# A change to a kernel

A Trainium2 kernel in raw Bass. Each change is traced through the code before it is run; then its result is given, and at the end why.

## The inputs

From the reference program:

~~~python
kernel_name = 'mk_perceiver_d4_seqx_r8_3ca508'
~~~

The reference program's inputs, by name, type and shape:

~~~text
x: float32 [1, 128, 512]
ctx_4096: float32 [1, 2048, 512]
mask_BxSxS2_ff0: float32 [1, 128, 2048]
mask_SxS2_bk0: bool [128, 2048]
mask_1x1xSxS2_ff0: float32 [1, 1, 128, 2048]
L0_xattn_wq: float32 [512, 4096]
L0_xattn_wk: float32 [512, 1024]
L0_xattn_wv: float32 [512, 1024]
L0_xattn_wo: float32 [4096, 512]
L0_attn_Wq: float32 [512, 512]
L0_attn_bq: float32 [512]
L0_attn_Wk: float32 [512, 512]
L0_attn_bk: float32 [512]
L0_attn_Wv: float32 [512, 512]
L0_attn_bv: float32 [512]
L0_attn_Wo: float32 [512, 512]
L0_attn_bo: float32 [512]
L0_ffn_weight: float32 [512, 512]
L0_ffn_bias: float32 [512]
L0_ffn_lora_A: float32 [3, 16, 512]
L0_ffn_lora_B: float32 [3, 512, 16]
L0_ffn_lora_start_indices: int32 [4]
L1_xattn_Wq_w: float32 [512, 512]
L1_xattn_Wq_b: float32 [512]
L1_xattn_Wk_w: float32 [512, 512]
L1_xattn_Wk_b: float32 [512]
L1_xattn_fn_w: float32 [512]
L1_xattn_qn_w: float32 [512]
L1_xattn_kn_w: float32 [512]
L1_attn_q_a_w: float32 [512, 192]
L1_attn_q_a_norm_w: float32 [192]
L1_attn_q_b_w: float32 [192, 6144]
L1_attn_kv_a_w: float32 [512, 128]
L1_attn_kv_a_norm_w: float32 [64]
L1_attn_kv_b_w: float32 [64, 8192]
L1_attn_o_w: float32 [4096, 512]
L1_attn_idx_wq_w: float32 [512, 2048]
L1_attn_idx_wk_w: float32 [512, 128]
L1_attn_idx_weights_w: float32 [512, 16]
L1_ffn_gate_w: float32 [8, 512]
L1_ffn_base_w: float32 [512, 512]
L1_ffn_base_b: float32 [512]
L1_ffn_lora_A: float32 [8, 16, 512]
L1_ffn_lora_B: float32 [8, 512, 16]
L2_xattn_w_q: float32 [512, 512]
L2_xattn_w_k: float32 [128, 512]
L2_xattn_w_v: float32 [128, 512]
L2_xattn_w_out: float32 [512, 512]
L2_attn_w_qa: float32 [512, 192]
L2_attn_g_qa: float32 [192]
L2_attn_w_qb: float32 [192, 6144]
L2_attn_w_kva: float32 [512, 128]
L2_attn_g_kva: float32 [64]
L2_attn_w_kvb: float32 [64, 8192]
L2_attn_w_o: float32 [4096, 512]
L2_ffn_W_org: float32 [512, 512]
L2_ffn_lora_down: float32 [8, 512, 64]
L2_ffn_lora_up: float32 [8, 64, 512]
L2_ffn_lora_keys: float32 [8, 128]
L2_ffn_Wq: float32 [128, 512]
L3_xattn_q_proj_w: float32 [4096, 512]
L3_xattn_k_proj_w: float32 [1024, 512]
L3_xattn_v_proj_w: float32 [1024, 512]
L3_xattn_o_proj_w: float32 [512, 4096]
L3_xattn_q_norm_w: float32 [128]
L3_xattn_k_norm_w: float32 [128]
L3_attn_Wqkv: float32 [512, 384]
L3_attn_bqkv: float32 [384]
L3_attn_Wo: float32 [128, 512]
L3_attn_bo: float32 [512]
L3_ffn_codebooks: float32 [32, 32, 16]
L3_ffn_bias: float32 [512]
L3_ffn_ln_weight: float32 [32]
L3_ffn_codes: int32 [32, 512]
L3_ffn_centroids: int32 [32, 32]
~~~

## The kernel

This version passes the check below. Parts that the changes do not touch are left out, as marked.

~~~python
from contextlib import ExitStack
import numpy as np
import concourse.bass as bass
from concourse import mybir
from concourse.alu_op_type import AluOpType as ALU
ACT = mybir.ActivationFunctionType
AX = mybir.AxisListType
F32 = mybir.dt.float32
F32R = mybir.dt.float32r
I32 = mybir.dt.int32
U8 = mybir.dt.uint8
P = 128
# ... lines 13 to 15 left out
KT = SK // P
# ... lines 17 to 19 left out
NG = 8
# ... lines 21 to 76 left out
        self.bank = [ctx.enter_context(nc.psum_tensor(f"bank{i}", [P, 512], F32)) for i in range(8)]
# ... lines 78 to 94 left out
        self.core, self.name = core, name
# ... lines 96 to 116 left out
        self.core, self.bank = core, bank
# ... lines 118 to 129 left out
        core, steps = self.core, Steps(dve, self.own)
# ... lines 131 to 155 left out
def rotary_cross_attention(core, name, wkq, wv, wo, mask, ctx_t, rotary):
# ... lines 157 to 163 left out
    with Stage(core, name) as st:
# ... lines 165 to 262 left out
        q_bank, wo_bank, rinv_bank, out_bank = core.bank[0], core.bank[1], core.bank[2], core.bank[7]
# ... lines 264 to 268 left out
        with nc.Block() as block:
# ... lines 270 to 335 left out
            def _(pe):
# ... lines 337 to 369 left out
                def group(g, first=False, last=False):
# ... lines 371 to 411 left out
                    def weigh(kt):
# ... lines 413 to 415 left out
                        three_passes(out_bank[:], (v_hi[:, kt, :], v_lo[:, kt, :]),
# ... lines 417 to 447 left out
            def _(act):
                norm.scalar(act)
                def split_values(half):
                    act.wait_ge(w_v_in, half * 16 + 16)
                    act.activation(wv_split[half][0], by_chunk, ACT.Copy).then_inc(wv_hi_kept, 1)
                def split_context(n):
                    act.wait_ge(ctx_in[n], 16)
                    act.activation(ctx_hi[:, :, chunk(n)], s_sb[:, :, chunk(n)], ACT.Copy).then_inc(ctx_hi_kept, 1)
                def keep_tile(i):
# ... lines 457 to 459 left out
                    act.activation(v_tile[i % 4], ring_bank(i)[:].rearrange("p (g d) -> p g d", g=HG),
                                   ACT.Copy).then_inc(tile_kept, 1)
                def split_w(g):
                    act.wait_ge(w_k_in, g * 16 + 16)
                    act.activation(w_hi[:], w_k[:], ACT.Copy).then_inc(w_hi_kept, 1)
                def swap_q(g):
                    act.wait_ge(q_proj, g + 1)
                    act.activation(aux[64:128, 0, :], q_bank[0:64, :], ACT.Copy)
                    act.activation(aux[0:64, 0, :], q_bank[64:128, :], ACT.Copy).then_inc(q_swapped, 1)
                def keep_q_hi(g):
                    act.wait_ge(q_raw_ready, g + 1)
                    act.activation(q_hi[:], q_raw, ACT.Copy).then_inc(q_hi_kept, 1)
# ... lines 472 to 491 left out
                def group(g, first=False, last=False):
                    def swap(n):
# ... lines 494 to 496 left out
                        act.activation(aux[64:128, n % 2, :], ring_bank(n)[0:64, :], ACT.Copy)
                        act.activation(aux[0:64, n % 2, :], ring_bank(n)[64:128, :], ACT.Copy).then_inc(k_swapped, 1)
                    def keep_hi(n):
                        act.wait_ge(raw_ready, g * NC + n + 1)
                        act.activation(k_hi[:, chunk(n)], raw[:, n, :], ACT.Copy).then_inc(k_hi_kept, 1)
# ... lines 502 to 509 left out
                    for n in range(4):
                        at = slice(4 * n, 4 * n + 4)
                        act.activation(v_hi[:, at, :], v_raw[:, at, :], ACT.Copy).then_inc(v_hi_kept, 1)
# ... lines 513 to 516 left out
                    for kt in range(KT):
# ... lines 518 to 520 left out
                        act.activation(p_hi[:, kt % 4, :], ring_bank(kt)[:], ACT.Copy).then_inc(p_hi_kept, 1)
# ... lines 522 to 531 left out
                    act.activation(rinv, rinv_bank[:], ACT.Copy).then_inc(rinv_kept, 1)
# ... lines 533 to 537 left out
            def _(dve):
# ... lines 539 to 572 left out
                def group(g, first=False, last=False):
# ... lines 574 to 621 left out
                    dve.tensor_tensor(o_t, out_bank[:], rinv, ALU.mult).then_inc(o_ready, 1)
# ... lines 623 to 628 left out
class ContextValues:
# ... lines 630 to 633 left out
        self.core, self.a = core, a
# ... lines 635 to 648 left out
    def tensor(self, pe, i, bank, part=0, parts=1):
# ... lines 650 to 659 left out
    def scalar(self, act, i, bank):
# ... lines 661 to 663 left out
        act.activation(self.tile[:, i % 2, :], bank[:], ACT.Copy).then_inc(self.kept, 1)
# ... lines 665 to 670 left out
def normed_cross_attention(core, name, wkq, wv, wo, mask, ctx_t, norm_cols):
# ... lines 672 to 677 left out
    with Stage(core, name) as st:
# ... lines 679 to 784 left out
        q_bank, wo_bank, rinv_bank, out_bank = core.bank[0], core.bank[1], core.bank[2], core.bank[7]
        ring_bank = lambda n: core.bank[3 + n % 4]
        bits = lambda t: t.bitcast(F32)
        with nc.Block() as block:
# ... lines 789 to 844 left out
            def _(pe):
# ... lines 846 to 886 left out
                def group(g, first=False, last=False):
                    def sum_squares(n):
# ... lines 889 to 891 left out
                        elif not first:
                            pe.wait_ge(o_ready, g)
                        pe.matmul(out_bank[:], core.ones_r[:], aux_hi[n % 2][:], start=True, stop=False)
                        pe.matmul(out_bank[:], core.ones_r[:], aux_lo[n % 2][:], start=False,
# ... lines 896 to 942 left out
                    def weigh(kt):
# ... lines 944 to 947 left out
                        three_passes(out_bank[:], (v_hi[:, kt, :], v_lo[:, kt, :]),
# ... lines 949 to 983 left out
            def _(act):
                norm.scalar(act)
                def split_w(g):
                    act.wait_ge(w_k_in, g * 16 + 16)
                    act.activation(w_hi[:], w_k[:], ACT.Copy).then_inc(w_hi_kept, 1)
# ... lines 989 to 998 left out
                def keep_q_hi(g):
                    act.wait_ge(q_raw_ready, g + 1)
                    act.activation(q_hi[:], q_raw[:], ACT.Copy).then_inc(q_hi_kept, 1)
                act.wait_ge(w_v_in, 16)
                act.activation(wv_hi, w_v[:], ACT.Copy).then_inc(wv_hi_kept, 1)
                def split_context(n):
                    act.wait_ge(ctx_in[n], 16)
                    act.activation(ctx_hi[:, :, chunk(n)], s_sb[:, :, chunk(n)], ACT.Copy).then_inc(ctx_hi_kept, 1)
                def keep_tile(i):
# ... lines 1008 to 1010 left out
                    act.activation(v_tile[i % 4], ring_bank(i)[:].rearrange("p (g d) -> p g d", g=HG),
                                   ACT.Copy).then_inc(tile_kept, 1)
# ... lines 1013 to 1030 left out
                def group(g, first=False, last=False):
# ... lines 1032 to 1038 left out
                    def root(n):
                        act.wait_ge(sumsq_ready, g * NC + n + 1)
                        act.activation(rms[:, n, :], out_bank[:], ACT.Ln, bias=core.eps5[:]).then_inc(rms_read, 1)
                        act.wait_ge(rms_read, g * NC + n + 1)
                        act.activation(rms[:, n, :], rms[:, n, :], ACT.Exp, scale=-0.5).then_inc(rms_ready, 1)
                    def keep_hi(n):
                        act.wait_ge(raw_ready, g * NC + n + 1)
                        act.activation(k_hi[:, chunk(n)], raw[:, n, :], ACT.Copy).then_inc(k_hi_kept, 1)
# ... lines 1047 to 1061 left out
                    for n in range(4):
                        at = slice(4 * n, 4 * n + 4)
                        act.activation(v_hi[:, at, :], v_raw[:, at, :], ACT.Copy).then_inc(v_hi_kept, 1)
# ... lines 1065 to 1068 left out
                    for kt in range(KT):
# ... lines 1070 to 1072 left out
                        act.activation(p_hi[:, kt % 4, :], ring_bank(kt)[:], ACT.Copy).then_inc(p_hi_kept, 1)
# ... lines 1074 to 1087 left out
                    act.activation(rinv[:], rinv_bank[:], ACT.Copy).then_inc(rinv_kept, 1)
# ... lines 1089 to 1093 left out
            def _(dve):
# ... lines 1095 to 1125 left out
                def group(g, first=False, last=False):
# ... lines 1127 to 1185 left out
                    dve.tensor_tensor(o_t[:], out_bank[:], rinv[:], ALU.mult).then_inc(o_ready, 1)
# ... lines 1187 to 1192 left out
class ContextKeys:
    def __init__(self, core, a):
        self.core, self.a = core, a
# ... lines 1196 to 1274 left out
    def scalar(self, act, kt):
# ... lines 1276 to 1289 left out
        if 1 <= kt <= KT:
            act.wait_ge(self.rstd_k_ready, kt)
            act.activation(self.raw[:, (kt - 1) % 4, :], self.raw[:, (kt - 1) % 4, :], ACT.Copy,
                           scale=self.rstd_k[:, kt - 1:kt]).then_inc(self.scaled, 1)
        if kt >= 3:
            act.wait_ge(self.turned, kt - 2)
            act.activation(self.k_t[:, kt - 3, :, :], self.core.bank[7][:].rearrange("p (c k) -> p c k", c=CT),
                           ACT.Copy).then_inc(self.kept, 1)
# ... lines 1298 to 1354 left out
        core.keys = keys = ContextKeys(core, a)
        core.values = values = ContextValues(core, a)
# ... lines 1357 to 1519 left out
def adapter_ffn(core, name, w_in_dram, rows, up_dram, adapters, rank, gate=False, starts=None,
                clamp_iota=None):
# ... lines 1522 to 1735 left out
class CodebookWeights:
    N = 32
    BG = 8
    def __init__(self, core, a):
        self.core, self.a = core, a
# ... lines 1741 to 1743 left out
        self.entry = st.sb("entry", [P, 1])
# ... lines 1745 to 1749 left out
    def issue(self, sp):
        sp.dma_start(self.codes[:], self.a["L3f_codes"]).then_inc(self.loaded, 16)
        sp.dma_start(self.entry[:], self.a["L3f_entry"]).then_inc(self.loaded, 16)
# ... lines 1753 to 1755 left out
    def mark(self, pool):
        pool.wait_ge(self.loaded, 48)
        for j in range(self.BG):
            pool.tensor_scalar(self.hot[:, j, :], self.codes[:, j, :], self.entry[:], None,
# ... lines 1760 to 1771 left out
    def scalar(self, act, t):
        act.wait_ge(self.w_ready, t + 1)
        act.activation(self.w_t[:, t, 0:D], self.core.bank[6][:], ACT.Copy)
        act.activation(self.w_t[:, t, D:], self.core.bank[7][:, 0:self.N], ACT.Copy).then_inc(self.w_copied, 1)
# ... lines 1776 to 1791 left out
        core.codebook = codebook = CodebookWeights(core, a)
# ... lines 1793 to 1971 left out
def feature_cross_attention(core, name, a):
    nc = core.nc
    with Stage(core, name) as st:
# ... lines 1975 to 2021 left out
        with nc.Block() as block:
# ... lines 2023 to 2069 left out
            def _(act):
# ... lines 2071 to 2084 left out
                for j in range(0, NC, 2):
                    act.wait_ge(p_turned, j + 1)
                    for kt in range(4 * j, 4 * j + 4):
                        act.activation(p_t[:, kt, :], core.bank[j][:, (kt % 4) * P:(kt % 4 + 1) * P],
                                       ACT.Copy, scale=rstd_f[:, kt:kt + 1]).then_inc(p_t_act, 1)
# ... lines 2090 to 2120 left out
    core.keys = None
def narrow_cross_attention(core, name, w_dram, w_out, mask_u8, ident_4, head_rows, ctx_t):
    nc = core.nc
    E = 16
    VW = 64
    LAG = 5
    MASKED = -float(2.0 ** 100)
    DVE_TILES = (2, 6, 10, 15)
    DVE_ROUNDS = (2, 6)
    LEAD = 5
    with Stage(core, name) as st:
        w = st.sb("w", [P, CT, 2 * P + D])
        w_o = st.sb("w_o", [P, CT, D])
        mask_b = st.sb("mask_b", [P, SK], U8)
        ident_in = st.sb("ident_in", [P, HG * P])
        heads_sb = st.sb("heads", [64, HG * P])
        w_in = st.sem("w_in")
        mask_in = st.sem("mask_in")
        def issue(sp):
            sp.dma_start(w[:], w_dram).then_inc(w_in, 16)
            sp.dma_start(mask_b[:], mask_u8).then_inc(mask_in, 16)
            sp.dma_start(ident_in[:], ident_4).then_inc(mask_in, 16)
            sp.dma_start(heads_sb[:], head_rows).then_inc(mask_in, 16)
            sp.dma_start(w_o[:], w_out).then_inc(w_in, 16)
        following = yield issue
        load_context = core.hold_context()
        norm = LayerNorm(core, st, core.bank[0])
        mask_sb = st.sb("mask", [P, SK], F32R)
        idents = st.sb("idents", [P, HG * P], F32R)
        ident_r = st.sb("ident_r", [P, P], F32R)
        max_rows = [st.sb(f"max_rows{b}", [P, P], F32R) for b in range(2)]
        k_hi = st.sb("k_hi", [P, SK], F32R)
        k_lo = st.sb("k_lo", [P, SK], F32R)
        q_hi = st.sb("q_hi", [P, HG * P], F32R)
        q_lo = st.sb("q_lo", [P, HG * P], F32R)
        v_hi = st.sb("v_hi", [P, KT, P], F32R)
        v_lo = st.sb("v_lo", [P, KT, P], F32R)
        k_st = [st.sb(f"k_st{b}", [P, SK], F32R) for b in range(2)]
        k_first = [st.sb(f"k_first{b}", [P, SK], F32R) for b in range(2)]
        q_st = [st.sb(f"q_st{b}", [P, HG * P], F32R) for b in range(2)]
        v_st = [st.sb(f"v_st{b}", [P, (KT + 1) * VW], F32R) for b in range(2)]
        junk = st.sb("junk", [P, 2, 512])
        part_max = [st.sb(f"part_max{b}", [P, HG, NC]) for b in range(2)]
        neg_max = st.sb("neg_max", [P, HG])
        o_st = [st.sb(f"o_st{b}", [VW, HG * P]) for b in range(2)]
        o_parts = st.sb("o_parts", [P, 3, HG * P])
        e_t = st.sb("e_t", [P, 4, HG * P])
        ctx = core.ctx_t
        core.drop_context()
        p_hi = st.sb("p_hi", [P, 8, HG * P], F32R)
        p_lo = st.sb("p_lo", [P, 8, HG * P], F32R)
        st.drop("ln_xn")
        st.drop("mask_b")
        q_sc = [st.sb(f"q_sc{b}", [P, HG * P], F32R) for b in range(2)]
        st.drop("w")
        k_st.append(st.sb("k_st2", [P, SK], F32R))
        context_in = st.sem("context_in")
        stacks_blank = st.sem("stacks_blank")
        mask_ready = st.sem("mask_ready")
        k_proj = st.sem("k_proj")
        q_proj = st.sem("q_proj")
        v_proj = st.sem("v_proj")
        hi_kept = st.sem("hi_kept")
        lo_kept = st.sem("lo_kept")
        k_in = [st.sem(f"k_in{b}") for b in range(3)]
        k_first_in = [st.sem(f"k_first_in{b}") for b in range(2)]
        keys_blank = st.sem("keys_blank")
        mask_moved = st.sem("mask_moved")
        mask_copied = st.sem("mask_copied")
        q_sc_in = [st.sem(f"q_sc_in{b}") for b in range(2)]
        v_kept = st.sem("v_kept")
        s_ready = st.sem("s_ready")
        s_seen = st.sem("s_seen")
        s_read = st.sem("s_read")
        max_ready = st.sem("max_ready")
        max_low = st.sem("max_low")
        round_dve = st.sem("round_dve")
        m_ready = st.sem("m_ready")
        m_kept = st.sem("m_kept")
        st_ready = st.sem("st_ready")
        exp_done = st.sem("exp_done")
        hi_ready = st.sem("hi_ready")
        low_pool = st.sem("low_pool")
        low_dve = st.sem("low_dve")
        pv_done = st.sem("pv_done")
        o_kept = st.sem("o_kept")
        o_in = [st.sem(f"o_in{b}") for b in range(2)]
        own = st.sem("own")
        o_scaled = st.sem("o_scaled")
# ... lines 2210 to 2218 stand in the diff
            return second + ([divmod(u, 16)] if 32 <= u < NG * 16 else [])
        bits = lambda t: t.bitcast(F32)
        by_pool = lambda t: t % KT not in DVE_TILES
        by_act = lambda t: t % KT not in DVE_ROUNDS
        rounded = lambda t: sum(by_act(i) for i in range(t + 1))
        pool_count = lambda t: sum(by_pool(i) for i in range(t))
        dve_count = lambda t: t - pool_count(t)
        by_half = lambda t: t.rearrange("p (a h q) -> p a h q", a=2, h=HG)
        by_head = lambda t: t.rearrange("p (h a q) -> p a h q", a=2, h=HG)
        e_of = lambda t: e_t[:, pool_count(t) % 4, :] if by_pool(t) else st_bank(t)[:]
        with nc.Block() as block:
            @block.gpsimd
            def _(pool):
                core.clear_stale(pool)
                for b in range(2):
                    pool.memset(bits(k_st[b][:]), 1.0).then_inc(keys_blank, 1)
                for b in range(2):
                    pool.memset(bits(k_first[b][:]), 1.0).then_inc(keys_blank, 1)
                for b in range(2):
                    pool.memset(bits(max_rows[b][:, 0:48]), 0.0)
                    pool.memset(bits(max_rows[b][:, 48 + 2 * HG:P]), 0.0)
                pool.tensor_tensor(ident_r[:], core.ident[:], core.ones[:], ALU.mult)
                for b in range(2):
                    pool.memset(bits(v_st[b][:]), 1.0)
                pool.wait_ge(mask_ready, 1)
                pool.wait_ge(norm.ready, 1)
                pool.memset(bits(q_sc[0][:]), 0.0)
                pool.memset(bits(q_sc[1][:]), 0.0).then_inc(stacks_blank, 1)
                def keep_max_low(g):
                    rows = max_rows[g % 2]
                    pool.wait_ge(max_ready, g * 2 + 2)
                    pool.tensor_tensor(rows[:, 48 + HG:48 + 2 * HG], neg_max[:], bits(rows[:, 48:48 + HG]),
                                       ALU.subtract).then_inc(max_low, 1)
                keep_max_low(0)
                pool.wait_ge(v_proj, 4)
                pool.memset(bits(k_st[2][:]), 1.0).then_inc(stacks_blank, 1)
                for t in range(NG * KT):
                    if t % KT == 10 and t // KT + 1 < NG:
                        keep_max_low(t // KT + 1)
                    if by_pool(t):
                        pool.wait_ge(hi_ready, rounded(t))
                        pool.tensor_tensor(p_lo[:, t % 8, :], e_of(t), bits(p_hi[:, t % 8, :]),
                                           ALU.subtract).then_inc(low_pool, 1)
            @block.sync
            def _(sp):
                if load_context:
                    sp.dma_start(ctx[:], ctx_t).then_inc(context_in, 16)
                def load_k(g, to, loaded):
                    for i, k in enumerate((k_hi, k_lo, k_hi)):
                        sp.dma_start(bits(to[i * E:(i + 1) * E, :]),
                                     bits(k[g * E:(g + 1) * E, :])).then_inc(loaded, 16)
                def load_q(g):
                    for i, q in enumerate((q_hi, q_hi, q_lo)):
                        sp.dma_start(bits(q_sc[g % 2][i * E:(i + 1) * E, :]),
                                     bits(q[g * E:(g + 1) * E, :])).then_inc(q_sc_in[g % 2], 16)
                def load_output(g):
                    sp.wait_ge(o_kept, g + 1)
                    for i in range(3):
                        sp.dma_start(o_parts[g * E:(g + 1) * E, i, :],
                                     o_st[g % 2][i * E:(i + 1) * E, :]).then_inc(o_in[g % 2], 16)
                sp.wait_ge(stacks_blank, 1)
                sp.wait_ge(hi_kept, NC)
                sp.wait_ge(lo_kept, NC)
                load_k(0, k_st[0], k_in[0])
                sp.wait_ge(hi_kept, NC + 1)
                sp.wait_ge(lo_kept, NC + 1)
                load_q(0)
                load_k(0, k_first[0], k_first_in[0])
                load_k(1, k_st[1], k_in[1])
                load_q(1)
                load_k(1, k_first[1], k_first_in[1])
                following(sp)
                sp.wait_ge(stacks_blank, 2)
                load_k(2, k_st[2], k_in[2])
                sp.wait_ge(m_ready, 1)
                load_q(2)
                for g in range(NG):
                    sp.wait_ge(st_ready, (g + 1) * KT)
                    if g + 3 < NG:
                        load_k(g + 3, k_st[g % 3], k_in[g % 3])
                        load_q(g + 3)
                    if g + 2 < NG:
                        load_k(g + 2, k_first[g % 2], k_first_in[g % 2])
                    if g > 0:
                        load_output(g - 1)
                load_output(NG - 1)
            @block.tensor
            def _(pe):
                pe.wait_ge(w_in, 32)
                if load_context:
                    pe.wait_ge(context_in, 16)
                for n in range(NC):
                    for c in range(CT):
                        mm = pe.matmul(k_bank(n)[:], w[:, c, 0:P], ctx[:, c, n * 512:(n + 1) * 512],
                                       start=(c == 0), stop=(c == CT - 1))
                    mm.then_inc(k_proj, 1)
                norm.tensor(pe)
                for h in range(HG):
                    for c in range(CT):
                        mm = pe.matmul(core.bank[5][:, h * P:(h + 1) * P],
                                       w[:, c, 2 * P + h * P:2 * P + (h + 1) * P], core.xn_t[:, c, :],
                                       start=(c == 0), stop=(c == CT - 1))
                mm.then_inc(q_proj, 1)
                def project_v(n, j):
                    if n == 3 and j == 0:
                        pe.wait_ge(lo_kept, 1)
                    kt = 4 * n + j
                    for c in range(CT):
                        mm = pe.matmul(v_bank(n)[:, j * P:(j + 1) * P], ctx[:, c, kt * P:(kt + 1) * P],
                                       w[:, c, P:2 * P], start=(c == 0), stop=(c == CT - 1))
                    if j == 3:
                        mm.then_inc(v_proj, 1)
                def score(g, n):
                    h, c = n // NC, n % NC
                    if n == 0 and g < 3:
                        pe.wait_ge(mask_copied, 4 + g // 2)
                    if n == 0:
                        pe.wait_ge(k_in[g % 3], 48 * (g // 3 + 1))
                        pe.wait_ge(q_sc_in[g % 2], 48 * (g // 2 + 1))
                    if g > 0 or n >= 2:
# ... lines 2339 to 2357 stand in the diff
                    for a, k in enumerate((k_first[g % 2], k_st[g % 3])):
                        half = slice(a * 256, (a + 1) * 256)
                        mm = pe.matmul(st_bank(t)[:, half], k[:, j * P:(j + 1) * P], q_st[g % 2][:, half],
                                       start=True, stop=True)
                    mm.then_inc(st_ready, 1)
                def weigh(t):
                    g, j = t // KT, t % KT
                    if by_pool(t):
                        pe.wait_ge(low_pool, pool_count(t + 1))
                    else:
# ... lines 2368 to 2377 stand in the diff
                    for j in range(4):
                        project_v(n, j)
                pe.wait_ge(lo_kept, NC + 1)
                pe.wait_ge(stacks_blank, 1)
                for n in range(16):
                    score(0, n)
                    if n % 2:
                        project_v(2 + n // 8, n // 2 % 4)
                pe.wait_ge(lo_kept, NC + 2)
                stack_queries(0)
                pe.wait_ge(lo_kept, 2 * NC + 1)
                pe.wait_ge(mask_moved, 2)
                for t in range(NG * KT + LAG):
                    g, j = t // KT, t % KT
                    if g < NG:
                        turned_score(g, j)
                    for of, n in scores_at(t):
                        score(of, n)
                    if g + 1 < NG and j == 13:
                        stack_queries(g + 1)
                    if t >= LAG:
                        weigh(t - LAG)
                norm.keep_clock(pe, 24)
                for h in range(HG):
                    pe.wait_ge(o_scaled, h + 1)
                    mm = pe.matmul(core.bank[1][:], o_parts[:, 0, h * P:(h + 1) * P], w_o[:, h, :], start=(h == 0),
                                   stop=(h == HG - 1))
                mm.then_inc(out_ready, 1)
            @block.scalar
            def _(act):
                norm.scalar(act)
                act.wait_ge(mask_ready, 1)
                act.wait_ge(keys_blank, 4)
                for b in range(2):
                    act.activation(k_first[b][64:128, :], bits(mask_sb[0:64, :]), ACT.Copy).then_inc(mask_moved, 1)
                for n in range(NC):
                    act.wait_ge(k_proj, n + 1)
                    act.activation(k_hi[:, n * 512:(n + 1) * 512], k_bank(n)[:], ACT.Copy).then_inc(hi_kept, 1)
                act.wait_ge(q_proj, 1)
                act.activation(q_hi[:], core.bank[5][:], ACT.Copy, scale=float(E ** -0.5)).then_inc(hi_kept, 1)
                for n in range(4):
                    act.wait_ge(v_proj, n + 1)
                    act.activation(v_hi[:, 4 * n:4 * n + 4, :], v_bank(n)[:].rearrange("p (k d) -> p k d", k=4),
                                   ACT.Copy).then_inc(hi_kept, 1)
                act.wait_ge(stacks_blank, 1)
                def keep_output(g):
# ... lines 2424 to 2430 stand in the diff
                        act.wait_ge(low_pool, pool_count(t) - 3)
                    act.activation(e_of(t), st_bank(t)[:], ACT.Exp).then_inc(exp_done, 1)
                def round_p(t):
                    if not by_act(t):
                        return
                    act.wait_ge(exp_done, t + 1)
                    if t >= 8:
                        act.wait_ge(pv_done, t - 7)
                    act.activation(p_hi[:, t % 8, :], e_of(t), ACT.Copy).then_inc(hi_ready, 1)
                for t in range(NG * KT):
                    g, j = t // KT, t % KT
                    exponential(t)
                    if t > 0:
                        round_p(t - 1)
                    if j == LAG + 1 and g > 0:
                        keep_output(g - 1)
                round_p(NG * KT - 1)
                keep_output(NG - 1)
            @block.vector
            def _(dve):
                dve.wait_ge(mask_in, 48)
                dve.tensor_scalar(mask_sb[:], mask_b[:], 1.0, -MASKED, ALU.subtract, ALU.mult).then_inc(mask_ready, 1)
                def copy_mask(b):
                    dve.tensor_copy(k_st[b][64:128, :], bits(mask_sb[64:128, :])).then_inc(mask_copied, 1)
                def fill_stacks():
                    dve.wait_ge(keys_blank, 2)
                    dve.wait_ge(mask_ready, 1)
                    copy_mask(0)
                    copy_mask(1)
                    for b in range(2):
                        dve.tensor_copy(q_st[b][64:128, :].rearrange("p (n q) -> p n q", n=2 * HG),
                                        core.ident[64:128, 64:128].unsqueeze(1).to_broadcast([64, 2 * HG, 64])
                                        ).then_inc(mask_copied, 1)
                norm.vector(dve, fill_stacks)
                for n in range(NC):
                    dve.wait_ge(hi_kept, n + 1)
                    at = slice(n * 512, (n + 1) * 512)
                    dve.tensor_tensor(k_lo[:, at], k_bank(n)[:], bits(k_hi[:, at]), ALU.subtract).then_inc(lo_kept, 1)
                dve.wait_ge(hi_kept, NC + 1)
                dve.scalar_tensor_tensor(q_lo[:], core.bank[5][:], float(E ** -0.5), bits(q_hi[:]), ALU.mult,
                                         ALU.subtract).then_inc(lo_kept, 1)
                dve.tensor_copy(idents[:], ident_in[:]).then_inc(mask_ready, 1)
                dve.wait_ge(mask_ready, 2)
                def split_v(n):
                    dve.wait_ge(hi_kept, NC + 2 + n)
                    at = slice(4 * n, 4 * n + 4)
                    dve.tensor_tensor(v_lo[:, at, :], v_bank(n)[:].rearrange("p (k d) -> p k d", k=4),
                                      bits(v_hi[:, at, :]), ALU.subtract).then_inc(lo_kept, 1)
                def take_max(g, n):
                    h, c = n // NC, n % NC
                    dve.wait_ge(s_ready, g * 16 + n + 1)
                    dve.sem_inc(s_seen, 1)
                    if g > 0 or n >= 2:
                        dve.wait_ge(s_read, g * 16 + n - 1)
                        dve.sem_inc(s_seen, 1)
                    dve.tensor_tensor_reduce(junk[:, n % 2, :], s_bank(n)[:], bits(mask_sb[:, c * 512:(c + 1) * 512]), 1.0,
                                             LOWEST, ALU.add, ALU.max, part_max[g % 2][:, h, c:c + 1]).then_inc(s_read, 1)
                def take_row_max(g):
                    dve.wait_ge(s_read, g * 16 + 16)
                    dve.tensor_reduce(max_rows[g % 2][:, 48:48 + HG], part_max[g % 2][:], AX.X, ALU.max,
                                      negate=True).then_inc(max_ready, 1)
                    if g > 0:
                        dve.wait_ge(max_low, g)
# ... lines 2494 to 2500 stand in the diff
                        dve.wait_ge(pv_done, (g - 1) * KT)
                    to = v_st[g % 2][:, 0:KT * VW].rearrange("p (k d) -> p k d", d=VW)
                    for half, v in enumerate((v_hi, v_lo)):
                        copy = dve.tensor_copy(to[:, :, half * E:(half + 1) * E], bits(v[:, :, g * E:(g + 1) * E]))
                    copy.then_inc(v_kept, 1)
                def low_half(t):
                    if 0 <= t < NG * KT and not by_pool(t):
                        if by_act(t):
                            dve.wait_ge(hi_ready, rounded(t))
                        else:
                            dve.wait_ge(exp_done, t + 1)
                            if t >= 8:
                                dve.wait_ge(pv_done, t - 7)
                            dve.tensor_copy(p_hi[:, t % 8, :], e_of(t)).then_inc(round_dve, 1)
                            dve.wait_ge(round_dve, t + 1 - rounded(t))
                        dve.tensor_tensor(p_lo[:, t % 8, :], e_of(t), bits(p_hi[:, t % 8, :]),
                                          ALU.subtract).then_inc(low_dve, 1)
                split_v(0)
                split_v(1)
                for n in range(16):
                    take_max(0, n)
                    if n == 10:
                        split_v(2)
                take_row_max(0)
                split_v(3)
                keep_queries(0)
                dve.wait_ge(lo_kept, 2 * NC + 1)
                dve.wait_ge(stacks_blank, 1)
                keep_v(0)
                for t in range(NG * KT + 2):
                    g, j = t // KT, t % KT
                    if g + 1 < NG and j == 11:
                        take_row_max(g + 1)
                    for of, n in scores_at(t):
                        take_max(of, n)
                    if g + 1 < NG and j == 14:
                        keep_queries(g + 1)
                    low_half(t - 2)
                    if t == 2:
                        dve.wait_ge(stacks_blank, 2)
                        copy_mask(2)
                    if g + 1 < NG and j == 15:
                        keep_v(g + 1)
                steps = Steps(dve, own)
                for b in range(2):
                    dve.wait_ge(o_in[b], 48 * (NG // 2))
                steps.then(dve.tensor_tensor(o_parts[:, 0, :], o_parts[:, 0, :], o_parts[:, 1, :], ALU.add))
                for h in range(HG):
                    at = slice(h * P, (h + 1) * P)
                    steps.then(dve.reciprocal(o_parts[:, 2, at], o_parts[:, 2, at]))
                    dve.tensor_tensor(o_parts[:, 0, at], o_parts[:, 0, at], o_parts[:, 2, at],
                                      ALU.mult).then_inc(o_scaled, 1)
                dve.wait_ge(out_ready, 1)
                dve.tensor_tensor(core.x[:], core.x[:], core.bank[1][:], ALU.add)
def latent_attention(core, name, a, causal, eps_inside):
    nc = core.nc
    QR, KR, RD = 192, 64, 64
    LO = QR - P
    PE_W = HG * RD
    QW = HG * HD + PE_W
    SCALE = float((HD + RD) ** -0.5)
    with Stage(core, name) as st:
        w_a = st.sb("w_a", [P, CT, QR + KR + RD])
        row_sb = st.sb("rows", [P, QR + KR])
        rot = st.sb("rot", [P, 2, RD])
        masked = st.sb("mask", [P, P])
        w_hi = [st.sb(f"w_hi{b}", [P, QW]) for b in range(2)]
        w_lo = [st.sb(f"w_lo{b}", [P, QW + HG * HD]) for b in range(2)]
        w_kb = [st.sb(f"w_kb{b}", [P, HG, P]) for b in range(2)]
        w_a_in = st.sem("w_a_in")
        rows_in = st.sem("rows_in")
        w_in = [st.sem(f"w_in{b}") for b in range(2)]
        o_in = [st.sem(f"o_in{b}") for b in range(2)]
        def issue(sp):
            sp.dma_start(w_a[:], a["w_a"]).then_inc(w_a_in, 16)
            sp.dma_start(row_sb[:], a["rows"].to_broadcast([P, QR + KR])).then_inc(rows_in, 16)
            sp.dma_start(rot[:], a["rot"]).then_inc(rows_in, 16)
            sp.dma_start(masked[:], a["causal"]).then_inc(rows_in, 16)
            for b in range(2):
                sp.dma_start(w_hi[b][:], a["hi"][b]).then_inc(w_in[b], 16)
# ... lines 2581 to 2650 left out
        with nc.Block() as block:
# ... lines 2652 to 2807 left out
            def _(act):
# ... lines 2809 to 2813 left out
                def split_high(g, b, i, used=True):
# ... lines 2815 to 2817 left out
                    for h in range(HG):
                        act.activation(wo_hi[b][:, h, :], w_o[b][:, h, :], ACT.Copy).then_inc(wo_hi_ready, 1)
# ... lines 2820 to 2832 left out
                def keep_q(g, used=True):
# ... lines 2834 to 2836 left out
                    act.activation(q_t[:], per_head(banks[0]), ACT.Copy).then_inc(q_copied, 1)
                def keep_v(g, b, used=True):
# ... lines 2839 to 2841 left out
                    act.activation(v_sb[b][:], per_head(banks[2]), ACT.Copy).then_inc(v_copied, 1)
                def step(g, b, i, before=True, this=True, after=True, further=True):
                    if before:
# ... lines 2845 to 2847 left out
                        act.activation(p_t[:], per_head(banks[6]), ACT.Copy).then_inc(p_t_ready, 1)
# ... lines 2849 to 2855 left out
                    if before:
# ... lines 2857 to 2859 left out
                        act.activation(o_hi[:], per_head(banks[7]), ACT.Copy).then_inc(o_hi_ready, 1)
# ... lines 2861 to 3037 left out
        core = Core(nc, ctx)
# ... lines 3039 to 3052 left out
def grouped(w_q, w_k, w_v, w_o):
# ... lines 3054 to 3057 left out
    return np.stack(per_group), w_o.reshape(NG, HG, HD, D).transpose(0, 2, 1, 3)
# ... lines 3059 to 3061 left out
def layouts(i):
# ... lines 3063 to 3080 left out
    a["L3x_cols"] = np.stack([i["L3_xattn_q_norm_w"], i["L3_xattn_k_norm_w"]], axis=1)
# ... lines 3082 to 3117 left out
    a["latent_rot"] = np.stack([np.concatenate([cos, cos], 1), np.concatenate([-sin, sin], 1)], axis=1)
# ... lines 3119 to 3157 left out
~~~

## The check

Each version is built for the chip and then run in the instruction-level simulator with its race detector on. The run must end, and the outputs must be finite and agree with the reference within bounds. A version can fail by a data race, a semaphore race, a deadlock, NaN or inf, wrong values, a read of memory that it has not written, or a refusal by the build. The simulator fills memory that was never written with NaN and refuses most reads of bytes that still belong to an earlier tile. The race detector takes semaphore waits and drains, with what follows from them, as order. Queue order serves between TensorE's matmuls and transposes, except in the row-tile case below; on another engine it does not order a compute instruction's write after an earlier compute instruction's read, whatever the distance. It also counts as data races, when nothing orders them, two engines on one PSUM bank and 32-partition quadrant, reads included; two matmuls from different row tiles of one tiling mode into one bank and quadrant; and two Pool instructions in which different Q7 cores both read or both write the same 16 partitions, the cores being counted from each operand's start partition. A wait on an engine's compute instruction covers its earlier compute instructions. Most reads of SBUF or PSUM bytes last written under another tensor's name are refused, padding included.

## Change 1, to the kernel above

~~~diff
--- before.py
+++ after.py
@@ -2210,9 +2210,14 @@
         out_ready = st.sem("out_ready")
         k_bank = lambda n: core.bank[1 + n]
         v_bank = lambda n: core.bank[(6, 7, 0, 1)[n]]
-        st_bank = lambda t: core.bank[t % 4]
+        ring = (0, 1, 2, 3, 7)
+        slots = [(t, stack) for t in range(NG * KT) for stack in ((False, True) if t % KT == 13 and t < NG * KT - KT
+                                                                  else (False,))]
+        slot_of = {entry: slot for slot, entry in enumerate(slots)}
+        st_bank = lambda t: core.bank[ring[slot_of[t, False] % 5]]
+        stack_bank = lambda g: core.bank[ring[slot_of[(g - 1) * KT + 13, True] % 5] if g else 6]
         s_bank = lambda n: core.bank[4 + n % 2]
-        out_bank = lambda g: core.bank[6 + g % 2]
+        out_bank = core.bank[6]
         def scores_at(t):
             second = [(1, n) for n in range(16) if n * 11 // 16 == t]
             u = t + LEAD + 16
@@ -2339,19 +2344,24 @@
                         pe.wait_ge(s_read, g * 16 + n - 1)
                     pe.matmul(s_bank(n)[:], q_sc[g % 2][:, h * P:(h + 1) * P], k_st[g % 3][:, c * 512:(c + 1) * 512],
                               start=True, stop=True).then_inc(s_ready, 1)
+                def wait_for_slot(slot):
+                    if slot >= 5:
+                        t, stack = slots[slot - 5]
+                        if stack:
+                            pe.wait_ge(m_kept, t // KT + 2)
+                        elif by_pool(t):
+                            pe.wait_ge(exp_done, t + 1)
+                        else:
+                            pe.wait_ge(low_dve, dve_count(t + 1))
                 def stack_queries(g):
                     pe.wait_ge(max_low, g + 1)
-                    if g >= 2:
-                        pe.wait_ge(o_kept, g - 1)
-                    pe.matmul(out_bank(g)[:], ident_r[:], q_sc[g % 2][:], start=True, stop=False)
-                    pe.matmul(out_bank(g)[:], max_rows[g % 2][:], idents[:], start=False, stop=True).then_inc(m_ready, 1)
+                    if g > 0:
+                        wait_for_slot(slot_of[(g - 1) * KT + 13, True])
+                    pe.matmul(stack_bank(g)[:], ident_r[:], q_sc[g % 2][:], start=True, stop=False)
+                    pe.matmul(stack_bank(g)[:], max_rows[g % 2][:], idents[:], start=False, stop=True).then_inc(m_ready, 1)
                 def turned_score(g, j):
                     t = g * KT + j
-                    if t >= 4:
-                        if by_pool(t - 4):
-                            pe.wait_ge(exp_done, t - 3)
-                        else:
-                            pe.wait_ge(low_dve, dve_count(t - 3))
+                    wait_for_slot(slot_of[t, False])
                     if j == 0:
                         pe.wait_ge(k_first_in[g % 2], 48 * (g // 2 + 1))
                         pe.wait_ge(m_kept, g + 1)
@@ -2368,10 +2378,9 @@
                         pe.wait_ge(low_dve, dve_count(t + 1))
                     if j == 0:
                         pe.wait_ge(v_kept, g + 1)
-                        if g >= 2:
-                            pe.wait_ge(o_kept, g - 1)
+                        pe.wait_ge(o_kept, g)
                     for p in (p_hi, p_lo):
-                        mm = pe.matmul(out_bank(g)[:], v_st[g % 2][:, j * VW:j * VW + P], p[:, t % 8, :],
+                        mm = pe.matmul(out_bank[:], v_st[g % 2][:, j * VW:j * VW + P], p[:, t % 8, :],
                                        start=(j == 0 and p is p_hi), stop=(j == KT - 1 and p is p_lo))
                     mm.then_inc(pv_done, 1)
                 for n in range(2):
@@ -2424,7 +2433,7 @@
                     act.wait_ge(pv_done, (g + 1) * KT)
                     if g >= 2:
                         act.wait_ge(o_in[g % 2], 48 * (g // 2))
-                    act.activation(by_head(o_st[g % 2][:]), by_half(out_bank(g)[0:VW, :]), ACT.Copy).then_inc(o_kept, 1)
+                    act.activation(by_head(o_st[g % 2][:]), by_half(out_bank[0:VW, :]), ACT.Copy).then_inc(o_kept, 1)
                 def exponential(t):
                     act.wait_ge(st_ready, t + 1)
                     if by_pool(t) and pool_count(t) >= 4:
@@ -2494,7 +2503,7 @@
                     dve.tensor_reduce(neg_max[:], part_max[g % 2][:], AX.X, ALU.max, negate=True).then_inc(max_ready, 1)
                 def keep_queries(g):
                     dve.wait_ge(m_ready, g + 1)
-                    dve.tensor_tensor(by_half(q_st[g % 2][0:64, :]), by_head(out_bank(g)[0:64, :]), by_head(heads_sb[:]),
+                    dve.tensor_tensor(by_half(q_st[g % 2][0:64, :]), by_head(stack_bank(g)[0:64, :]), by_head(heads_sb[:]),
                                       ALU.mult).then_inc(m_kept, 1)
                 def keep_v(g):
                     if g >= 2:
~~~

### Trace

**Step 1. Hunks in order.**
- Hunk 1 makes a five-bank ring `ring = (0, 1, 2, 3, 7)` indexed by a `slots` list. It redefines `st_bank`, adds `stack_bank(g)` (bank 6 for g = 0, a ring bank otherwise), and turns `out_bank` from banks 6 and 7 by parity into bank 6 alone.
- Hunk 2 adds `wait_for_slot`, using `m_kept`, `exp_done` and `low_dve`. `stack_queries` loses its `o_kept` wait and writes `stack_bank(g)`. `turned_score` calls `wait_for_slot`.
- Hunk 3 makes `weigh` wait `pe.wait_ge(o_kept, g)` at every j == 0, where it was `g - 1` from g = 2, and accumulate in the single `out_bank`.
- Hunk 4 makes `keep_output` read `out_bank[0:VW, :]`.
- Hunk 5 makes `keep_queries` read `stack_bank(g)`.

**Step 2. Slot numbering against issue order.** KT is 16: `split_v` covers 4 tiles for each of 4 values, and the codes 0 to 15 agree. Entries run (0,F) to (13,F) in slots 0 to 13, (13,T) in slot 14, (14,F) in slot 15, (29,F) in slot 30, (29,T) in slot 31. The last, (127,F), is slot 127 + 7 = 134, bank ring[4] = 7. PE issues `turned_score(g, j)` first in a trip and `stack_queries(g + 1)` later in trip j == 13, so the list order equals PE issue order. Stack 1 lands in ring[14 % 5] = bank 7 and stack 2 in ring[31 % 5] = bank 1. The lookup `(g - 1) * KT + 13` has an entry for g = 1 to 7 (t = 13 to 109, all below 112).

**Step 3. Is each ring slot free before it is rewritten?** For t = 5, slot 5 looks at slot 0: t = 0 is a Pool tile, whose only PSUM reader is the exponential, and `exp_done >= 1` covers it. For t = 7, slot 2 is tile 2, a DVE tile whose exponential sits in the bank; `low_dve >= dve_count(3) = 1` comes after both the rounding and the subtraction that read it. For t = 14, slot 15 looks at slot 10, tile 10: `low_dve >= 3`. For t = 18, slot 19 looks at slot 14, the stack: `m_kept >= 13 // 16 + 2 = 2`, the count after `keep_queries(1)`. For stack 1, slot 14 looks at slot 9, tile 9: `exp_done >= 10`. Every previous user of a slot is covered by name.

**Step 4. First use of banks 7 and 6.** Does tile 4 in bank 7 meet leftovers of `v_bank(1)`? The main loop is behind `pe.wait_ge(lo_kept, 2 * NC + 1)` with NC = 4, so 9: four key halves, one query, four value halves. The ACT read of each value bank precedes its subtraction through `hi_kept`. Stack 0 in bank 6 follows `lo_kept >= NC + 2 = 6`, which includes `split_v(0)`, the last reader of bank 6. `weigh(0)` then overwrites bank 6 after `turned_score(0, 0)` has waited `m_kept >= 1`, so `keep_queries(0)` has read it. No collision arises there.

**Step 5. Does the DVE's part of the new waits cycle?** At PE trip 20, slot 21 looks at slot 16, tile 15, a DVE tile: `low_dve >= 4`. `low_half(15)` runs in DVE trip 17, after `scores_at(<= 17)` whose matmuls PE issued by trip 17. `keep_queries(1)` in DVE trip 14 needs `m_ready >= 2` from PE trip 13, which needs `max_low >= 2`; Pool produces it at its t = 10 from `take_row_max(1)` of DVE trip 11. None of these needs PE past trip 13, so this chain moves.

**Step 6. The single output bank: what does `weigh` wait for at j == 0?** With LAG = 5, PE trip t ends with `weigh(t - LAG)`. Tile 0 has g = 0 and waits `o_kept >= 0`, already true. Tile 16 has g = 1, j = 0 and is weighed in PE trip 21, where `pe.wait_ge(o_kept, g)` asks for `o_kept >= 1`. The previous text asked for nothing at g = 1. The only increment of `o_kept` in the printed code is the ACT copy in `keep_output`, so one call, `keep_output(0)`, must finish first.

**Step 7. Where does ACT reach `keep_output(0)`?** The ACT loop reads
`exponential(t)`, then `round_p(t - 1)`, then `if j == LAG + 1 and g > 0: keep_output(g - 1)`.
The first t with j == 6 and g > 0 is t = 22. So ACT must first pass `exponential(22)`, which begins with `act.wait_ge(st_ready, t + 1)`, meaning `st_ready >= 23`. The diff leaves this loop alone.

**Step 8. Who supplies the 23rd `st_ready`?** Each `turned_score` ends with one `mm.then_inc(st_ready, 1)`. By the end of the turned scores of trip 21, tiles 0 to 21 have given 22. The 23rd is `turned_score(1, 6)` in PE trip 22, after `weigh(16)` in PE's stream. The wait in `weigh(16)` blocks that stream: the Trainium skill's PSUM page has matmuls start and complete in program order, and its TensorE page limits reordering to weight loads pulled ahead, so the later matmul cannot run first. ACT is stated there to be strict FIFO, so its copy cannot overtake the exponential either.

The cycle is therefore:
- PE, trip 21: waits `o_kept >= 1`; 22 turned scores issued.
- ACT, t = 22: waits `st_ready >= 23`; `keep_output(0)` lies behind it.

**Step 9. Could another source break it?** `keep_output(0)` itself needs `pv_done >= 16`, which `weigh(15)` in trip 20 gives, so its data is ready; only its place in the ACT queue is late, by one trip. The final `keep_output(NG - 1)` lies after the loop. The lines around 2339 to 2357 are in the diff, and none increments `o_kept` or `st_ready`. The cycle does not depend on timing: both streams are fixed Python unrollings.

**Step 10. Remaining places.** `keep_output` reads bank 6 after `pv_done >= (g + 1) * KT`, so the reader side is ordered. The operands keep their previous shapes and dtypes: a [P, 512] bank split by `by_head` or `by_half`, with one PSUM input in `keep_queries`. No SBUF is added. The body of `norm.keep_clock` is left out, and it runs only after the loop.

**Step 11. Weighing.** Steps 2 to 5 find the new slot waits sound, and no earlier race shows before trip 21. Steps 6 to 8 give a wait cycle between TensorE and ScalarE that every schedule meets at tile 16, before any output is written. DVE, Pool and SP then starve behind those two. The forecast is a deadlock.

Verdict before the run: it deadlocks (chance of passing: 3 in 100).

### Result

The version deadlocked.

~~~text
DeadlockException: Deadlock detected!
simulate(): machine quiescent with 53 timeline(s) still parked — deadlock:
  core 0 I-5277: parked on SemWait { wait: SyncWait { sync_type: semaphore, id: 189, ant_name: Some("L2x_hi_ready"), wait_mode: sem_ge_imm, wait_value: Some(19), wait_reg: None }, receive_overhead_ns: 35 }
  core 0 I-5502: parked on SemWait { wait: SyncWait { sync_type: semaphore, id: 166, ant_name: Some("L2x_st_ready"), wait_mode: sem_ge_imm, wait_value: Some(32), wait_reg: None }, receive_overhead_ns: 0 }
  core 0 I-5908: parked on SemWait { wait: SyncWait { sync_type: semaphore, id: 185, ant_name: Some("L2x_o_kept"), wait_mode: sem_ge_imm, wait_value: Some(1), wait_reg: None }, receive_overhead_ns: 29 }
[cut]
~~~

## Trying a fix

Steps 6 to 8 found it. The parked `o_kept` 1 is PE's wait in `weigh(16)`; `hi_ready` 19 is Pool at tile 21, behind ACT's `exponential(22)`; `st_ready` 32 is SP's. The remaining list is cut. `keep_output(0)` must precede `exponential(22)`.

~~~diff
--- before.py
+++ after.py
@@ -2452,5 +2452,5 @@
                     if t > 0:
                         round_p(t - 1)
-                    if j == LAG + 1 and g > 0:
+                    if j == LAG and g > 0:
                         keep_output(g - 1)
                 round_p(NG * KT - 1)
~~~

At t = 21 ACT needs `st_ready >= 22`, which PE gives before `weigh(16)`, then `pv_done >= 16` from trip 20, so `o_kept` reaches 1. The same offsets hold at tiles 32 to 112. `o_in` for `o_st` comes from outputs two groups back, already issued by SP. No semaphore total or space changes. The remaining risk is a fault in the ring that the deadlock hid, especially in later groups; the printed waits cover its reuse. Chance of passing: 90 in 100.

The patched version passed the check.

The pass confirms that moving the copy to `j == LAG` breaks the cycle and that the ring passes with it; the patched version was not run on a chip. The patch cures the fault and keeps the whole change. `exponential(22)` now stands behind the wait for `pv_done >= 16`, which adds no order: its own `st_ready >= 23` is given after `weigh(16)` in PE's stream in any case. The try's "must precede" holds for PE's order as printed; weighing tile 16 after `turned_score(1, 6)` would also break this cycle.

## Why change 1 failed

A wait placed in one in-order queue may not depend on an increment that another queue reaches only after work issued behind that wait. The changed `pe.wait_ge(o_kept, g)` in `weigh` broke this rule. Before, alternating banks 6 and 7 let `weigh` ask only for `g - 1` from g = 2, first at trip 37, well after ACT's copy. A chip would hang too: the code fixes the waits, and the PSUM page has matmuls in program order and ScalarE strict FIFO (chip not run).

The trace in hindsight. The forecast of the trace was right, by the real cause. Steps 6 to 8 decided it, and both of their counts hold on recounting. The slot sums of steps 2, 3 and 5 recount correctly: slot 134, bank 7 for stack 1, bank 1 for stack 2, `low_dve` of 4 at trip 20. The result settles the doubt of step 9, whether another source could raise `o_kept`: none did. The patched version's pass also bears out the conclusions of steps 2 to 5 on the new ring under this check. One sentence of step 5 is false, "None of these needs PE past trip 13": `keep_queries(1)` stands behind `take_max(2, 3)` in the DVE's queue, whose score PE issues in trip 14, and `low_half(15)` stands behind a score of trip 17. PE first waits for them in trips 16 and 20, so its conclusion stands. Step 10 touches `norm.keep_clock`, whose body is left out.

To carry over. When a wait is added or tightened, as where two alternating accumulators become one, find the trip in which the other engine makes the awaited increment, and check that neither it nor anything ahead of it in that engine's queue needs, directly or through a third engine, an instruction issued after the new wait.
